# A change to a kernel

A Trainium2 kernel in Tile for eight cores. Each change is traced through the code before it is run; then its result is given, and at the end why.

## The inputs

From the reference program:

~~~python
kernel_name = 'mk_adj_resnorm_d4_adj_r2_09accc'
~~~

The reference program's inputs, by name, type and shape, before any split over the cores:

~~~text
x: bfloat16 [16, 512, 128]
adj: bfloat16 [512, 512]
L0_gnn_node_vec1: bfloat16 [512, 10]
L0_gnn_node_vec2: bfloat16 [10, 512]
L0_gnn_W: bfloat16 [896, 128]
L0_gnn_b: bfloat16 [128]
L1_gnn_W1: bfloat16 [256, 128]
L1_gnn_b1: bfloat16 [256]
L1_gnn_g1: bfloat16 [256]
L1_gnn_be1: bfloat16 [256]
L1_gnn_W2: bfloat16 [128, 256]
L1_gnn_b2: bfloat16 [128]
L1_gnn_g2: bfloat16 [128]
L1_gnn_be2: bfloat16 [128]
L2_gnn_Wg0: bfloat16 [128, 128]
L2_gnn_bg0: bfloat16 [128]
L2_gnn_Wg1: bfloat16 [128, 128]
L2_gnn_bg1: bfloat16 [128]
L2_gnn_Wih: bfloat16 [4, 512, 128]
L2_gnn_Whh: bfloat16 [4, 512, 128]
L2_gnn_bih: bfloat16 [4, 512]
L2_gnn_bhh: bfloat16 [4, 512]
L3_gnn_alpha_train: bfloat16 [512]
L3_gnn_w: bfloat16 [128, 128]
L3_gnn_d: bfloat16 [128]
L3_gnn_fc_in_w: bfloat16 [128, 128]
L3_gnn_fc_in_b: bfloat16 [128]
~~~

## The kernel

This version passes the check below.

~~~python
import math
from contextlib import ExitStack
from concourse import mybir
BF = mybir.dt.bfloat16
F32 = mybir.dt.float32
I32 = mybir.dt.int32
ALU = mybir.AluOpType
ACTF = mybir.ActivationFunctionType
AX = mybir.AxisListType
def input_shard_spec():
    return {"x": (("core_a", "core_b", "hbm"), None, None)}
def kernel(tc, ins, outs):
    nc = tc.nc
    out = outs[0]
    GROUPS = [list(range(8))]
    DT = 1.0 / 8.0
    EPS = 1e-5
    S128 = math.sqrt(128.0)
    V, A, P, TE = nc.vector, nc.scalar, nc.gpsimd, nc.tensor
    mm = nc.tensor.matmul
    GATE = [0, 1, 2, 3]
    with ExitStack() as es:
        sb = es.enter_context(tc.sbuf_pool(name="sb", bufs=1))
        wk = es.enter_context(tc.sbuf_pool(name="wk", bufs=2))
        pp = es.enter_context(tc.psum_pool(name="pp", bufs=1))
        es.enter_context(tc.manual_schedule())
        cnt = [0]
        def T(shape, dt, name):
            return sb.tile(shape, dt, name=name)
        def PS(bank, shape=(128, 512), dt=F32):
            cnt[0] += 1
            return pp.tile(list(shape), dt, name="ps%d" % cnt[0], offset=2048 * bank)
        A_sb = T([128, 4, 512], BF, "A_sb")
        xr = T([128, 2, 4, 128], BF, "xr")
        nv1 = T([128, 4, 10], BF, "nv1")
        nv2 = T([10, 512], BF, "nv2")
        W0 = T([128, 7, 128], BF, "W0")
        W1n = T([128, 2, 128], BF, "W1n")
        W2n = T([128, 256], BF, "W2n")
        Wg0 = T([128, 128], BF, "Wg0")
        Wg1 = T([128, 128], BF, "Wg1")
        Wihn = T([128, 4, 4, 128], BF, "Wihn")
        Whhn = T([128, 3, 4, 128], BF, "Whhn")
        w3 = T([128, 128], BF, "w3")
        fc = T([128, 128], BF, "fc")
        alp = T([128, 4], BF, "alp")
        b8 = T([128, 4, 128], BF, "b8")
        cols = T([128, 12], BF, "cols")
        adjv = ins["adj"].rearrange("(p t) m -> p t m", t=4)
        nc.sync.dma_start(out=nv1[:], in_=ins["L0_gnn_node_vec1"].rearrange("(p t) k -> p t k", t=4))
        nc.scalar.dma_start(out=nv2[:], in_=ins["L0_gnn_node_vec2"][:, :])
        nc.scalar.dma_start(out=alp[:], in_=ins["L3_gnn_alpha_train"].rearrange("(p t) -> p t", t=4))
        nc.sync.dma_start(out=A_sb[:, 0:2, :], in_=adjv[:, 0:2, :])
        nc.scalar.dma_start(out=A_sb[:, 2:4, :], in_=adjv[:, 2:4, :])
        nc.sync.dma_start(out=xr[:], in_=ins["x"].rearrange("b (p t) d -> p b t d", t=4))
        nc.scalar.dma_start(out=W0[:], in_=ins["L0_gnn_W"].rearrange("(k d) o -> d k o", d=128))
        A.preload_act_table_set("natural_log_exp_and_others")
        idn = T([128, 128], BF, "idn")
        ones = T([128, 128], BF, "ones")
        nones = T([128, 1], BF, "nones")
        E4 = T([128, 4, 512], BF, "E4")
        onesw = T([128, 512], BF, "onesw")
        V.memset(idn[:], 0.0)
        V.memset(onesw[:], 1.0)
        V.memset(ones[:], 1.0)
        V.memset(E4[:], 0.0)
        V.memset(nones[:], -1.0)
        V.memset(b8[:], 0.0)
        P.affine_select(out=idn[:], in_=idn[:], compare_op=ALU.not_equal, fill=1.0, base=0,
                        pattern=[[-1, 128]], channel_multiplier=1)
        Cm = T([128, 128], BF, "Cm")
        P.tensor_scalar(Cm[:], idn[:], -1.0 / 128.0, None, ALU.add)
        P.affine_select(out=E4[:], in_=E4[:], compare_op=ALU.not_equal, fill=1.0, base=0,
                        pattern=[[1, 4], [-1, 512]], channel_multiplier=4)
        def col(name, j, n=1):
            nc.sync.dma_start(out=cols[:, j:j + n], in_=ins[name][:].rearrange("(c p) -> p c", p=128))
        col("L0_gnn_b", 0)
        nc.sync.dma_start(out=W1n[:], in_=ins["L1_gnn_W1"].rearrange("(c p) d -> p c d", p=128))
        nc.sync.dma_start(out=W2n[:], in_=ins["L1_gnn_W2"][:, :])
        nc.sync.dma_start(out=w3[:], in_=ins["L3_gnn_w"][:, :])
        col("L3_gnn_d", 9)
        nc.sync.dma_start(out=fc[:], in_=ins["L3_gnn_fc_in_w"][:, :])
        col("L1_gnn_g1", 1, 2)
        col("L1_gnn_be1", 3, 2)
        nc.sync.dma_start(out=Wihn[:], in_=ins["L2_gnn_Wih"].rearrange("q (g m) h -> m q g h", g=4))
        col("L3_gnn_fc_in_b", 10)
        col("L1_gnn_g2", 5)
        col("L1_gnn_be2", 6)
        nc.sync.dma_start(out=Wg0[:], in_=ins["L2_gnn_Wg0"][:, :])
        nc.sync.dma_start(out=Wg1[:], in_=ins["L2_gnn_Wg1"][:, :])
        col("L2_gnn_bg0", 7)
        col("L2_gnn_bg1", 8)
        nc.sync.dma_start(out=b8[0:4], in_=ins["L2_gnn_bih"].rearrange("q (g m) -> g q m", g=4))
        nc.sync.dma_start(out=b8[4:8], in_=ins["L2_gnn_bhh"].rearrange("q (g m) -> g q m", g=4))
        nc.sync.dma_start(out=Whhn[:], in_=ins["L2_gnn_Whh"][1:4].rearrange("q (g m) h -> m q g h", g=4))
        b0c, g1c, be1c, g2c, be2c = cols[:, 0:1], cols[:, 1:3], cols[:, 3:5], cols[:, 5:6], cols[:, 6:7]
        bg0c, bg1c, d3c, fcbc = cols[:, 7:8], cols[:, 8:9], cols[:, 9:10], cols[:, 10:11]
        def bc(ap, n=128):
            return ap.to_broadcast([128, n])
        def rep4(ap, k=4):
            return ap.unsqueeze(1).to_broadcast([ap.shape[0], k, 128])
        def rb(ap):
            return ap.unsqueeze(2).to_broadcast([128, ap.shape[1], 128])
        WihT = T([128, 4, 4, 128], BF, "WihT")
        WhhT = T([128, 3, 4, 128], BF, "WhhT")
        idf = T([128, 128], F32, "idf")
        wTf = T([128, 2, 128], F32, "wTf")
        dcl = T([128, 1], F32, "dcl")
        idc = T([128, 128], F32, "idc")
        M1 = T([128, 128], F32, "M1")
        M2 = T([128, 128], F32, "M2")
        M4 = T([128, 128], F32, "M4")
        Q = T([128, 9, 128], F32, "Q")
        ImM = T([128, 128], F32, "ImM")
        S = T([128, 8, 128], F32, "S")
        Fb = T([128, 9, 128], F32, "Fb")
        G = T([128, 9, 128], BF, "G")
        bin9 = T([128, 9], F32, "bin9")
        Gp = T([128, 9, 128], BF, "Gp")
        Pn = T([128, 4, 512], BF, "Pn")
        P2T = T([128, 4, 512], BF, "P2T")
        P3T = T([128, 4, 512], BF, "P3T")
        alf = T([128, 4], F32, "alf")
        ind = T([128, 4, 256], BF, "ind")
        icol = T([128, 4], BF, "icol")
        Dg0 = T([128, 128], BF, "Dg0")
        ale = T([128, 4], F32, "ale")
        m1c = T([128, 4], F32, "m1c")
        alcb = T([128, 4], BF, "alcb")
        PT = T([128, 4, 512], BF, "PT")
        tmpP = T([128, 4, 512], BF, "tmpP")
        SH = 0.125
        CB = [float(math.comb(8, a)) for a in range(9)]
        def f_tr(W, D, q, bank, eng):
            p = PS(bank, (128, 4, 128), BF)
            for s in range(4):
                TE.transpose(p[:, s, :], W[:, q, GATE[s], :], idn[:])
            return lambda e=eng: e(out=D[:, q], in_=p[:])
        def f_c0():
            P.memset(m1c[:], -1.0)
            P.tensor_copy(out=idf[:], in_=idn[:])
            P.tensor_scalar(idc[:], idf[:], 1.0 - DT, None, ALU.mult)
            P.tensor_scalar(Q[:, 0, :], idf[:], -1.0 / 128.0, None, ALU.add)
            P.tensor_scalar(S[:, 7, :], Q[:, 0, :], DT, None, ALU.mult)
            for a in range(9):
                P.memset(bin9[:, a:a + 1], CB[a] / (128.0 * SH))
        def f_m2():
            p = PS(2, (128, 128))
            mm(p[:], lhsT=wTf[:, 1, :], rhs=wTf[:, 0, :], start=True, stop=True)
            V.scalar_tensor_tensor(out=M1[:], in0=p[:], scalar=DT, in1=idc[:], op0=ALU.mult, op1=ALU.add)
        def f_a():
            p = PS(3, (128, 2, 128))
            mm(p[:, 0, :], lhsT=M1[:], rhs=Q[:, 0, :], start=True, stop=True, skip_group_check=True)
            mm(p[:, 1, :], lhsT=M1[:], rhs=M1[:], start=True, stop=True, skip_group_check=True)
            A.copy(out=Q[:, 1, :], in_=p[:, 0, :])
            A.copy(out=M2[:], in_=p[:, 1, :])
        def f_b():
            p = PS(0, (128, 3, 128))
            mm(p[:, 0:2, :], lhsT=M2[:], rhs=Q[:, 0:2, :], start=True, stop=True, skip_group_check=True)
            mm(p[:, 2, :], lhsT=M2[:], rhs=M2[:], start=True, stop=True, skip_group_check=True)
            def ev():
                A.copy(out=Q[:, 2:4, :], in_=p[:, 0:2, :])
                A.copy(out=M4[:], in_=p[:, 2, :])
            return ev
        def f_c():
            p = PS(0, (128, 4, 128))
            mm(p[:], lhsT=M4[:], rhs=Q[:, 0:4, :], start=True, stop=True)
            return lambda: A.copy(out=Q[:, 4:8, :], in_=p[:])
        def f_d(bank):
            p = PS(bank, (128, 128))
            mm(p[:], lhsT=M4[:], rhs=Q[:, 4, :], start=True, stop=True)
            return lambda: V.tensor_copy(out=Q[:, 8, :], in_=p[:])
        def f_S(a, bank):
            p = PS(bank, (128, 128))
            mm(p[:], lhsT=ImM[:], rhs=S[:, a, :], start=True, stop=True)
            def ev():
                V.scalar_tensor_tensor(out=S[:, a - 1, :], in0=Q[:, 8 - a, :], scalar=DT * CB[a], in1=p[:],
                                       op0=ALU.mult, op1=ALU.add)
                if a == 1:
                    P.tensor_add(out=S[:, 0, :], in0=S[:, 0, :], in1=Q[:, 0, :])
            return ev
        def f_F(i, bank):
            p = PS(bank, (128, 3, 128))
            mm(p[:], lhsT=fc[:], rhs=Qb[:, 3 * i:3 * i + 3, :], start=True, stop=True)
            return lambda eng: eng(out=Fb[:, 3 * i:3 * i + 3, :], in_=p[:])
        def f_G(a):
            if a == 8:
                P.tensor_copy(out=G[:, 8, :], in_=Fb[:, 0, :])
            else:
                P.tensor_scalar(Fb[:, 8 - a, :], Fb[:, 8 - a, :], CB[a], None, ALU.mult)
                P.tensor_add(out=G[:, a, :], in0=Fb[:, 8 - a, :], in1=S[:, a, :])
        betc = T([128, 9], BF, "betc")
        Qb = T([128, 9, 128], BF, "Qb")
        def f_B0(bank):
            p = PS(bank, (128, 9))
            for k in range(9):
                mm(p[:, k:k + 1], lhsT=Qb[:, k, :], rhs=fcbc, start=True, stop=True, skip_group_check=True)
            return lambda: V.tensor_mul(out=betc[:], in0=p[:], in1=bin9[:])
        def f_Gp(i, bank):
            p = PS(bank, (128, 3, 128))
            mm(p[:], lhsT=Cm[:], rhs=G[:, 3 * i:3 * i + 3, :], start=True, stop=False, skip_group_check=True)
            for j in range(3):
                k = 8 - 3 * i - j
                mm(p[:, j, :], lhsT=bc(betc[:, k:k + 1]), rhs=idn[:], start=False, stop=(j == 2),
                   skip_group_check=True)
            return lambda eng: eng(out=Gp[:, 3 * i:3 * i + 3, :], in_=p[:])
        def f_P(dst, src, u, bank, ks=(0, 1, 2, 3), p=None):
            if p is None:
                p = PS(bank)
            for t in ks:
                mm(p[:], lhsT=Pn[:, t, u::4], rhs=src[:, t, :], start=(t == 0), stop=(t == 3))
            if ks[-1] < 3:
                return p
            return lambda eng: eng(out=dst[:, u, :], in_=p[:])
        def f_al():
            P.tensor_scalar(ale[:], ale[:], 1.0, None, ALU.add)
            P.tensor_tensor(out=alf[:], in0=ale[:], in1=m1c[:], op=ALU.pow)
            P.tensor_scalar(alf[:], alf[:], 0.5 * DT, None, ALU.mult)
            P.tensor_copy(out=alcb[:], in_=alf[:])
        def f_ind():
            P.tensor_add(out=icol[:], in0=idn[:, 0:4], in1=idn[:, 4:8])
            for s in range(4):
                P.tensor_copy(out=ind[:, s, :], in_=bc(icol[:, GATE[s]:GATE[s] + 1], 256))
            P.tensor_mul(out=Dg0[:], in0=idn[:], in1=bc(bg0c))
        def f_PT0(u):
            (P if u < 2 else V).tensor_sub(out=tmpP[:, u, :], in0=AT[:, u, :], in1=E4[:, u, :])
        def f_PT(u):
            P.tensor_mul(out=PT[:, u, :], in0=tmpP[:, u, :], in1=al_bc[:])
        def warm(bank, n, w=512):
            p = PS(bank)
            for _ in range(n):
                mm(p[:, 0:w], lhsT=onesw[:, 0:128], rhs=onesw[:, 0:w], start=True, stop=True)
        A.activation(ale[:], alp[:], ACTF.Exp, scale=-1.0)
        f_c0()
        warm(7, 5, 384)
        nv1T = T([10, 4, 128], BF, "nv1T")
        p = PS(0, (128, 4, 128), BF)
        for t in range(4):
            TE.transpose(p[0:10, t, :], nv1[:, t, :], idn[:])
        V.tensor_copy(out=nv1T[:], in_=p[0:10])
        warm(7, 3, 256)
        mx = T([128, 4], F32, "mx")
        nmx = T([128, 4], F32, "nmx")
        ssum = T([128, 4], F32, "ssum")
        zs = []
        for t in range(4):
            p = PS(1 + t)
            mm(p[:], lhsT=nv1T[:, t, :], rhs=nv2[:], start=True, stop=True)
            z = T([128, 512], F32, "z%d" % t)
            V.tensor_scalar(z[:], p[:], 0.0, 0.0, ALU.max, ALU.max, accum_out=mx[:, t:t + 1])
            V.tensor_scalar(nmx[:, t:t + 1], mx[:, t:t + 1], -1.0, None, ALU.mult)
            zs.append(z)
        def expo(t):
            e = wk.tile([128, 512], BF, name="e")
            A.activation(e[:], zs[t][:], ACTF.Exp, bias=nmx[:, t:t + 1], accum_out=ssum[:, t:t + 1])
        AT = T([128, 4, 512], BF, "AT")
        pA = [PS(b, (128, 4, 128), BF) for b in (5, 6, 7, 0)]
        for t in range(4):
            for u in range(4):
                TE.transpose(pA[u][:, t, :], A_sb[:, t, u::4], idn[:])
        def evA(eng, u):
            eng(out=AT[:, u, :].rearrange("q (p t) -> q t p", t=4), in_=pA[u][:])
        expo(0)
        expo(1)
        evA(A.copy, 0)
        expo(2)
        evA(A.copy, 1)
        expo(3)
        evA(V.tensor_copy, 2)
        evA(V.tensor_copy, 3)
        xT = T([128, 2, 512], BF, "xT")
        p = PS(1, (128, 2, 4, 128), BF)
        for b in range(2):
            for t in range(4):
                TE.transpose(p[:, b, t, :], xr[:, b, t, :], idn[:])
        A.copy(out=xT[:, 0, :].rearrange("q (p t) -> q t p", t=4), in_=p[:, 0])
        pxT = p
        def bcast(cl, name, bank, eng):
            p = PS(bank)
            for t in range(4):
                mm(p[:], lhsT=bc(cl[:, t:t + 1]), rhs=E4[:, t, :], start=(t == 0), stop=(t == 3))
            r = T([128, 512], BF, name)
            eng(out=r[:], in_=p[:])
            return r
        wt = T([128, 5, 128], F32, "wt")
        P.tensor_add(out=wt[:, 0, :], in0=W0[:, 0, :], in1=idn[:])
        P.tensor_add(out=wt[:, 1:3, :], in0=W0[:, 1:3, :], in1=W0[:, 3:5, :])
        P.tensor_copy(out=wt[:, 3:5, :], in_=W0[:, 5:7, :])
        dj = T([128, 4, 128], BF, "dj")
        for t in range(4):
            P.tensor_mul(out=dj[:, t, :], in0=A_sb[:, t, t::4], in1=idn[:])
        P.tensor_scalar(dcl[:], d3c, 0.0, 1.0, ALU.max, ALU.min)
        wm = T([128, 5], F32, "wm")
        V.tensor_reduce(out=wm[:], in_=wt[:], op=ALU.add, axis=AX.X)
        V.tensor_scalar(wm[:], wm[:], -1.0 / 128.0, None, ALU.mult)
        Wc = T([128, 5, 128], BF, "Wc")
        P.tensor_tensor(out=Wc[:], in0=wt[:], in1=rb(wm[:]), op=ALU.add)
        AE = T([128, 4, 512], BF, "AE")
        for u in range(3):
            P.tensor_add(out=AE[:, u, :], in0=AT[:, u, :], in1=E4[:, u, :])
        rs = T([128, 4], F32, "rs")
        V.reciprocal(rs[:], ssum[:])
        a4 = T([128, 4], BF, "a4")
        V.tensor_mul(out=a4[:], in0=ssum[:], in1=rs[:])
        V.tensor_copy(out=xT[:, 1, :].rearrange("q (p t) -> q t p", t=4), in_=pxT[:, 1])
        s_bc = T([128, 512], BF, "s_bc")
        p = PS(2)
        for u in range(4):
            mm(p[:], lhsT=ones[:], rhs=AT[:, u, :], start=(u == 0), stop=(u == 3))
        A.copy(out=s_bc[:], in_=p[:])
        pd = PS(4, (128, 4))
        for t in range(4):
            for u in range(4):
                mm(pd[:, t:t + 1], lhsT=AT[:, u, t::4], rhs=ones[:, 0:1], start=(u == 0), stop=False)
            for u in range(4):
                mm(pd[:, t:t + 1], lhsT=A_sb[:, u, t::4], rhs=ones[:, 0:1], start=False, stop=False)
            mm(pd[:, t:t + 1], lhsT=dj[:, t, :], rhs=nones[:], start=False, stop=True)
        a_bc = bcast(a4, "a_bc", 3, A.copy)
        p_m1 = PS(1, (128, 128), BF)
        TE.transpose(p_m1[:], w3[:], idn[:])
        lnd = T([128, 4], F32, "lnd")
        dinv = T([128, 4], F32, "dinv")
        dinvb = T([128, 4], BF, "dinvb")
        A.activation(lnd[:], pd[:], ACTF.Ln, bias=1.0)
        A.activation(dinvb[:], lnd[:], ACTF.Exp, scale=-0.5)
        A.activation(dinv[:], lnd[:], ACTF.Exp, scale=-0.5)
        A.copy(out=wTf[:, 0, :], in_=p_m1[:])
        A.mul(wTf[:, 1, :], p_m1[:], dcl[:, 0:1])
        scl = T([128, 4, 2, 512], BF, "scl")
        for b in range(2):
            V.tensor_mul(out=scl[:, 0, b], in0=xT[:, b], in1=s_bc[:])
            V.tensor_mul(out=scl[:, 1, b], in0=scl[:, 0, b], in1=s_bc[:])
        f_PT0(2)
        f_PT0(3)
        for b in range(2):
            V.tensor_mul(out=scl[:, 2, b], in0=xT[:, b], in1=a_bc[:])
            V.tensor_mul(out=scl[:, 3, b], in0=scl[:, 2, b], in1=a_bc[:])
            if b == 0:
                V.tensor_add(out=AE[:, 3, :], in0=AT[:, 3, :], in1=E4[:, 3, :])
        x1 = T([128, 2, 4, 128], BF, "x1")
        x1d = T([128, 2, 4, 128], BF, "x1d")
        pl0 = [PS(5, (128, 4, 128)), PS(6, (128, 4, 128))]
        for b in range(2):
            mm(pl0[b][:], lhsT=bc(b0c), rhs=rep4(Cm[:]), start=True, stop=False, skip_group_check=True)
        def l0mm(b, ks):
            for k in ks:
                for t in range(4):
                    src = xT[:, b, t::4] if k == 0 else scl[:, k - 1, b, t::4]
                    mm(pl0[b][:, t, :], lhsT=src, rhs=Wc[:, k, :], start=False, stop=(t == 3 and k == 4),
                       skip_group_check=True)
        l0mm(0, (0,))
        l0mm(1, (0,))
        di_bc = bcast(dinvb, "di_bc", 7, A.copy)
        l0mm(0, (1, 2, 3, 4))
        l0mm(1, (1, 2, 3, 4))
        AH = T([128, 4, 512], BF, "AH")
        for u in (2, 3):
            P.tensor_mul(out=AH[:, u, :], in0=AE[:, u, :], in1=di_bc[:])
        V.tensor_mul(out=AH[:, 0:2, :], in0=AE[:, 0:2, :], in1=di_bc[:].unsqueeze(1).to_broadcast([128, 2, 512]))
        f_m2()
        P.tensor_sub(out=ImM[:], in0=idf[:], in1=M1[:])
        f_ind()
        f_al()
        W12T = T([128, 4, 128], BF, "W12T")
        p = PS(0, (128, 4, 128), BF)
        for j, s in enumerate([W1n[:, 0, :], W1n[:, 1, :], W2n[:, 0:128], W2n[:, 128:256]]):
            TE.transpose(p[:, j, :], s, idn[:])
        pW12 = p
        def sumsq(p, n, eng, name):
            if eng is A:
                ss = T([128, n], F32, "ss" + name)
                for t in range(n):
                    j2 = wk.tile([128, 128], BF, name="j2a")
                    A.activation(j2[:], p[:, t, :], ACTF.Square, accum_out=ss[:, t:t + 1])
                return ss[:], 1.0 / 128.0
            st = T([128, n, 6], F32, "st" + name)
            mv = T([128, n, 2], F32, "mv" + name)
            for t in range(n):
                V.bn_stats(out=st[:, t, :], in_=p[:, t, :])
            for t in range(n):
                V.bn_aggr(out=mv[:, t, :], in_=st[:, t, :])
            return mv[:, :, 1], 1.0
        def rstd_act(r, ss, scale, n, name):
            l = wk.tile([128, n], F32, name="ln" + name)
            A.activation(l[:], ss, ACTF.Ln, scale=scale, bias=EPS)
            A.activation(r, l[:], ACTF.Exp, scale=-0.5)
        r0 = [T([128, 4], F32, "rl0_%d" % b) for b in range(2)]
        rd0 = [T([128, 4], F32, "rdl0_%d" % b) for b in range(2)]
        ss = [sumsq(pl0[0], 4, A, "l0"), sumsq(pl0[1], 4, V, "l0")]
        for b in range(2):
            rstd_act(r0[b][:], *ss[b], 4, "l0%d" % b)
            V.tensor_mul(out=rd0[b][:], in0=r0[b][:], in1=dinv[:])
            V.tensor_tensor(out=x1d[:, b], in0=pl0[b][:], in1=rb(rd0[b][:]), op=ALU.mult)
        A.copy(out=W12T[:], in_=pW12[:])
        f_a()
        warm(1, 4)
        snd1 = T([128, 2, 3], F32, "snd1")
        snd2 = T([128, 1, 3], F32, "snd2")
        P.memset(snd1[:], 1.0)
        P.memset(snd2[:], 1.0)
        for u in range(2):
            f_PT0(u)
        agT = T([128, 2, 512], BF, "agT")
        pag = [PS(7), PS(0)]
        h1p = {}
        st1 = T([128, 2, 2, 6], F32, "st1")
        def agg1(b, us):
            for u in us:
                mm(pag[b][:], lhsT=x1d[:, b, u, :], rhs=AH[:, u, :], start=(u == 0), stop=(u == 3))
        def w1mm(b):
            for c in range(2):
                p = PS(3 + 2 * b + c)
                mm(p[:], lhsT=W12T[:, c, :], rhs=agT[:, b, :], start=True, stop=True)
                V.bn_stats(out=st1[:, c, b, :], in_=p[:])
                h1p[b, c] = p
        for b in range(2):
            V.tensor_tensor(out=x1[:, b], in0=pl0[b][:], in1=rb(r0[b][:]), op=ALU.mult)
        agg1(0, range(4))
        A.copy(out=agT[:, 0, :], in_=pag[0][:])
        agg1(1, range(3))
        w1mm(0)
        agg1(1, (3,))
        A.copy(out=agT[:, 1, :], in_=pag[1][:])
        evS = f_S(7, 1)
        w1mm(1)
        for c in range(2):
            V.bn_aggr(out=snd1[:, c, 1:3], in_=st1[:, c, :, :])
        def send(snd, n, name):
            rcv = T([128, 8, n, 3], F32, name)
            with tc.collective(replica_groups=GROUPS, shared_outs=[rcv[:]], sems=1) as cc:
                inc = cc.remote_dma_broadcast_einops(rcv[:].rearrange("p r c k -> p r (c k)"),
                                                     snd[:].rearrange("p c k -> p (c k)"),
                                                     remote_sem=cc.sems[0], repeat="R p f -> S p R f")
                cc.wait_inc(cc.sems[0], inc, acquire=[rcv[:]])
            return rcv
        def bn_scale(rcv, n, gam, bet, name, mid):
            mv = T([128, n, 2], F32, name + "mv")
            for c in range(n):
                V.bn_aggr(out=mv[:, c, :], in_=rcv[:, :, c, :])
            mid()
            rstd = T([128, n], F32, name + "r")
            l = T([128, n], F32, name + "l")
            A.activation(l[:], mv[:, :, 1], ACTF.Ln, bias=EPS)
            A.activation(rstd[:], l[:], ACTF.Exp, scale=-0.5)
            sc = T([128, n], F32, name + "sc")
            nsc = T([128, n], F32, name + "nsc")
            sh = T([128, n], F32, name + "sh")
            V.scalar_tensor_tensor(out=nsc[:], in0=rstd[:], scalar=-1.0, in1=gam, op0=ALU.mult, op1=ALU.mult)
            V.tensor_mul(out=sc[:], in0=rstd[:], in1=gam)
            for c in range(n):
                V.scalar_tensor_tensor(out=sh[:, c:c + 1], in0=mv[:, c, 0:1], scalar=nsc[:, c:c + 1],
                                       in1=bet[:, c:c + 1], op0=ALU.mult, op1=ALU.add)
            return sc, sh
        for t in range(2):
            P.tensor_sub(out=A_sb[:, t, t::4], in0=A_sb[:, t, t::4], in1=idn[:])
        rcv1 = send(snd1, 2, "rcv1")
        for t in range(2, 4):
            P.tensor_sub(out=A_sb[:, t, t::4], in0=A_sb[:, t, t::4], in1=idn[:])
        def f_Pn(t, eng):
            if eng is A:
                A.mul(Pn[:, t, :], A_sb[:, t, :], alf[:, t:t + 1])
            else:
                V.tensor_scalar(Pn[:, t, :], A_sb[:, t, :], alf[:, t:t + 1], None, ALU.mult)
        evS()
        f_b()()
        al_bc = bcast(alcb, "al_bc", 2, A.copy)
        for u in range(4):
            f_PT(u)
        evS = f_S(6, 1)
        evt1 = f_tr(Wihn, WihT, 1, 7, A.copy)
        evt = f_tr(Wihn, WihT, 2, 2, A.copy)
        f_Pn(0, V)
        f_Pn(1, V)
        def mid1():
            evS()
        sc1, sh1 = bn_scale(rcv1, 2, g1c, be1c, "e1", mid1)
        evt1()
        P.tensor_copy(out=Qb[:, 0:4], in_=Q[:, 0:4])
        oT = T([128, 2, 512], BF, "oT")
        st2 = T([128, 2, 6], F32, "st2")
        hh = T([128, 2, 2, 512], BF, "hh")
        hl = T([128, 2, 512], BF, "hl")
        po = [PS(7), PS(1)]
        for b in range(2):
            A.activation(hh[:, b, 0, :], h1p[b, 0][:], ACTF.Relu, bias=sh1[:, 0:1], scale=sc1[:, 0:1])
            V.tensor_scalar(hl[:, b, :], h1p[b, 1][:], sc1[:, 1:2], sh1[:, 1:2], ALU.mult, ALU.add)
            V.tensor_scalar(hh[:, b, 1, :], hl[:, b, :], 0.0, None, ALU.max)
            for c in range(2):
                mm(po[b][:], lhsT=W12T[:, 2 + c, :], rhs=hh[:, b, c, :], start=(c == 0), stop=(c == 1))
            if b == 0:
                fc_ev = f_c()
                evt()
        fc_ev()
        f_Pn(2, A)
        f_Pn(3, A)
        evS = f_S(5, 0)
        for b in range(2):
            V.bn_stats(out=st2[:, b, :], in_=po[b][:])
            A.copy(out=oT[:, b, :], in_=po[b][:])
        V.bn_aggr(out=snd2[:, 0, 1:3], in_=st2[:])
        rcv2 = send(snd2, 1, "rcv2")
        evS()
        px2a = [PS(3, (128, 2, 128)), PS(7, (128, 2, 128))]
        px2b = PS(5, (128, 4, 128))
        for h in range(2):
            mm(px2a[h][:], lhsT=idn[:], rhs=x1[:, 0, 2 * h:2 * h + 2], start=True, stop=False, skip_group_check=True)
        mm(px2b[:], lhsT=idn[:], rhs=x1[:, 1], start=True, stop=False, skip_group_check=True)
        evS = f_S(4, 0)
        evt0 = f_tr(Wihn, WihT, 0, 1, A.copy)
        evP = [f_P(P2T, PT, 0, 4)]
        pP = f_P(P2T, PT, 1, 2, (0, 1))
        P.tensor_copy(out=Qb[:, 4:8], in_=Q[:, 4:8])
        def mid2():
            evS()
        sc2, sh2 = bn_scale(rcv2, 1, g2c, be2c, "e2", mid2)
        SC = T([128, 128], BF, "SC")
        DC = T([128, 128], BF, "DC")
        V.tensor_scalar(SC[:], Cm[:], sc2[:, 0:1], None, ALU.mult)
        V.tensor_scalar(DC[:], Cm[:], sh2[:, 0:1], None, ALU.mult)
        evt0()
        evP[0](A.copy)
        x2 = T([128, 2, 4, 128], BF, "x2")
        for t in range(4):
            mm(px2a[t // 2][:, t % 2, :], lhsT=oT[:, 0, t::4], rhs=SC[:], start=False, stop=False,
               skip_group_check=True)
        for h in range(2):
            mm(px2a[h][:], lhsT=ones[:], rhs=rep4(DC[:], 2), start=False, stop=True, skip_group_check=True)
        for t in range(4):
            mm(px2b[:, t, :], lhsT=oT[:, 1, t::4], rhs=SC[:], start=False, stop=False, skip_group_check=True)
        mm(px2b[:], lhsT=ones[:], rhs=rep4(DC[:]), start=False, stop=True, skip_group_check=True)
        evP.append(f_P(P2T, PT, 1, 2, (2, 3), pP))
        evS = f_S(3, 0)
        evd = f_d(1)
        pP = f_P(P2T, PT, 2, 6, (0, 1))
        st2x = T([128, 8, 6], F32, "st2x")
        mv2x = T([128, 8, 2], F32, "mv2x")
        r2x = T([128, 8], F32, "r2x")
        mh = T([128, 4], F32, "mh")
        P.memset(mh[:], -0.5)
        for t in range(2):
            j2 = wk.tile([128, 128], BF, name="j2a")
            A.activation(j2[:], px2a[0][:, t, :], ACTF.Square, scale=1.0 / S128, accum_out=mv2x[:, t, 1:2])
            V.bn_stats(out=st2x[:, 2 + t, :], in_=px2a[1][:, t, :])
        for t in (2, 3):
            V.bn_aggr(out=mv2x[:, t, :], in_=st2x[:, t, :])
        l2x = T([128, 4], F32, "l2x")
        A.activation(l2x[:], mv2x[:, 0:4, 1], ACTF.Ln, bias=EPS)
        A.activation(r2x[:, 0:4], l2x[:], ACTF.Exp, scale=-0.5)
        A.preload_act_table_set("sigmoid_and_others")
        for h in range(2):
            sl = slice(2 * h, 2 * h + 2)
            V.tensor_tensor(out=x2[:, 0, sl], in0=px2a[h][:], in1=rb(r2x[:, sl]), op=ALU.mult)
        for t in range(4):
            V.bn_stats(out=st2x[:, 4 + t, :], in_=px2b[:, t, :])
        for t in range(4):
            V.bn_aggr(out=mv2x[:, 4 + t, :], in_=st2x[:, 4 + t, :])
        evd()
        evS()
        P.tensor_scalar(l2x[:], mv2x[:, 4:8, 1], EPS, None, ALU.add)
        P.tensor_tensor(out=r2x[:, 4:8], in0=l2x[:], in1=mh[:], op=ALU.pow)
        VC = V.tensor_copy
        hT = T([128, 2, 512], BF, "hT")
        HB = T([128, 2, 512], BF, "HB")
        ag = T([128, 2, 512], BF, "ag")
        h1 = T([128, 2, 512], BF, "h1")
        gr = T([128, 2, 4, 128], BF, "gr")
        gp = {}
        def ev_v(dst, src, relu):
            V.tensor_scalar(dst, src, 0.0, None, ALU.max) if relu else VC(out=dst, in_=src)
        def ev_a(dst, src, relu):
            A.activation(dst, src, ACTF.Relu if relu else ACTF.Copy)
        HF = (slice(0, 256), slice(256, 512))
        def g1h(h, bank):
            p = PS(bank, (128, 256))
            for u in range(4):
                mm(p[:], lhsT=x2[:, 0, u, :], rhs=AT[:, u, HF[h]], start=(u == 0), stop=(u == 3))
            (ev_v if h else ev_a)(ag[:, 0, HF[h]], p[:], False)
        def g2p(h, bank):
            p = PS(bank, (128, 256))
            gp["g2", h] = p
            mm(p[:], lhsT=Dg0[:], rhs=s_bc[:, HF[h]], start=True, stop=False)
        def g2h(h):
            p = gp["g2", h]
            mm(p[:], lhsT=Wg0[:], rhs=ag[:, 0, HF[h]], start=False, stop=True)
            (ev_v if h else ev_a)(h1[:, 0, HF[h]], p[:], True)
        def g3p(h, bank):
            p = PS(bank, (128, 2, 128))
            gp["g3", h] = p
            mm(p[:], lhsT=bc(bg1c), rhs=rep4(idn[:], 2), start=True, stop=False, skip_group_check=True)
        def g3h(h):
            p = gp["g3", h]
            for t in range(2):
                mm(p[:, t, :], lhsT=h1[:, 0, 2 * h + t::4], rhs=Wg1[:], start=False, stop=(t == 1),
                   skip_group_check=True)
            (ev_v if h else ev_a)(gr[:, 0, 2 * h:2 * h + 2], p[:], False)
        def g4h(h, bank):
            p = PS(bank, (128, 256))
            for u in range(4):
                mm(p[:], lhsT=gr[:, 0, u, :], rhs=AT[:, u, HF[h]], start=(u == 0), stop=(u == 3))
            (ev_v if h else ev_a)(hT[:, 0, HF[h]], p[:], True)
        def g1(us, bank, ev=None):
            if us[0] == 0:
                gp[1] = PS(bank)
            for u in us:
                mm(gp[1][:], lhsT=x2[:, 1, u, :], rhs=AT[:, u, :], start=(u == 0), stop=(u == 3))
            if us[-1] == 3:
                ev(ag[:, 1, :], gp[1][:], False)
        def g2(bank, ev):
            p = PS(bank)
            mm(p[:], lhsT=Dg0[:], rhs=s_bc[:], start=True, stop=False)
            mm(p[:], lhsT=Wg0[:], rhs=ag[:, 1, :], start=False, stop=True)
            ev(h1[:, 1, :], p[:], True)
        def g3(bank, ev):
            p = PS(bank, (128, 4, 128))
            mm(p[:], lhsT=bc(bg1c), rhs=rep4(idn[:]), start=True, stop=False, skip_group_check=True)
            for t in range(4):
                mm(p[:, t, :], lhsT=h1[:, 1, t::4], rhs=Wg1[:], start=False, stop=(t == 3), skip_group_check=True)
            ev(gr[:, 1], p[:], False)
        def g4(bank, ev):
            p = PS(bank)
            for u in range(4):
                mm(p[:], lhsT=gr[:, 1, u, :], rhs=AT[:, u, :], start=(u == 0), stop=(u == 3))
            ev(hT[:, 1, :], p[:], True)
        units = []
        for b in range(2):
            us = []
            for half in range(2):
                sl = slice(256 * half, 256 * half + 256)
                us.append(dict(q=0, k=0, n=256, x=hT[:, b, sl], dst=HB[:, b, sl], last=True))
            for q, n, e in ((1, 256, 512), (2, 170, 510), (3, 128, 512)):
                for k in range(q + 1):
                    us.append(dict(q=q, k=k, n=n, x=HB[:, b, k:e:q + 1], dst=HB[:, b, q:e:q + 1], last=(k == q)))
            units.append(us)
        NU = len(units[0])
        def slots(k):
            return ((0, 0), (1, 1), (2, 2), (3, 3)) if k else ((0, 0), (1, 3), (2, 2))
        def pre(b, i):
            if i >= NU:
                return
            u = units[b][i]
            n, q, k = u["n"], u["q"], u["k"]
            if q < 3:
                g = PS(4 * b + 2 * (i % 2), (128, 4, 256))
            else:
                g = PS(4 * b + 2 + i % 2, (128, 4, 128))
            u["g"] = g
            if k:
                parts = ((slice(0, 4), slice(0, 4)),) if q == 3 else ((slice(0, 2), slice(0, 2)), (slice(2, 4), slice(2, 4)))
            elif q == 3:
                parts = ((slice(0, 2), slice(0, 4, 3)), (slice(2, 3), slice(2, 3)))
            else:
                parts = ((slice(0, 2), slice(0, 4, 3)), (slice(2, 3), slice(2, 3)))
            for m, (d, s) in enumerate(parts):
                mm(g[:, d, 0:n], lhsT=b8[:, q, :], rhs=ind[:, s, 0:n], start=(m == 0 or q < 3), stop=False,
                   skip_group_check=True)
            if k > 0:
                for j, w in slots(k):
                    mm(g[:, j, 0:n], lhsT=WihT[:, q, w, :], rhs=u["x"], start=False, stop=False, skip_group_check=True)
        def rec(b, i):
            u = units[b][i]
            g, n, q, k = u["g"], u["n"], u["q"], u["k"]
            for j, w in slots(k):
                if k:
                    mm(g[:, j, 0:n], lhsT=WhhT[:, q - 1, w, :], rhs=units[b][i - 1]["h"], start=False,
                       stop=True, skip_group_check=True)
                else:
                    mm(g[:, j, 0:n], lhsT=WihT[:, q, w, :], rhs=u["x"], start=False, stop=True, skip_group_check=True)
        def gates(b, i):
            u = units[b][i]
            g, n, k = u["g"], u["n"], u["k"]
            gt = wk.tile([128, 256], BF, name="gt%d" % b)
            sg = wk.tile([128, 3, 256], BF, name="sg%d" % b)
            u["o"] = sg[:, 2 if k else 1, 0:n]
            A.activation(sg[:, 0:2, 0:n], g[:, 0:2, 0:n], ACTF.Sigmoid)
            A.activation(gt[:, 0:n], g[:, 2, 0:n], ACTF.Tanh)
            c = wk.tile([128, 256], BF, name="c%d" % b)
            u["c"] = c
            if k:
                fcv = wk.tile([128, 256], BF, name="fc%d" % b)
                V.tensor_mul(out=fcv[:, 0:n], in0=sg[:, 1, 0:n], in1=units[b][i - 1]["c"][:, 0:n])
                V.tensor_mul(out=c[:, 0:n], in0=sg[:, 0, 0:n], in1=gt[:, 0:n])
                V.tensor_add(out=c[:, 0:n], in0=c[:, 0:n], in1=fcv[:, 0:n])
            else:
                V.tensor_mul(out=c[:, 0:n], in0=sg[:, 0, 0:n], in1=gt[:, 0:n])
        def osig(b, i):
            u = units[b][i]
            if u["k"] and "od" not in u:
                u["od"] = True
                A.activation(u["o"], u["g"][:, 3, 0:u["n"]], ACTF.Sigmoid)
        def outp(b, i):
            u = units[b][i]
            g, n = u["g"], u["n"]
            osig(b, i)
            tcn = wk.tile([128, 256], BF, name="tc%d" % b)
            A.activation(tcn[:, 0:n], u["c"][:, 0:n], ACTF.Tanh)
            if u["last"]:
                V.tensor_mul(out=u["dst"], in0=u["o"], in1=tcn[:, 0:n])
            else:
                h = wk.tile([128, 256], BF, name="h%d" % b)
                V.tensor_mul(out=h[:, 0:n], in0=u["o"], in1=tcn[:, 0:n])
                u["h"] = h[:, 0:n]
        x3 = T([128, 2, 4, 128], BF, "x3")
        x3T = T([128, 2, 4, 128], BF, "x3T")
        st3 = T([128, 2, 4, 6], F32, "st3")
        mv3 = T([128, 2, 4, 2], F32, "mv3")
        ve3 = T([128, 2, 4], F32, "ve3")
        r3 = T([128, 2, 4], F32, "r3")
        p3 = {}
        def l_mm(b, ts, bank):
            p = PS(bank, (128, len(ts), 128))
            for i, t in enumerate(ts):
                p3[b, t] = p[:, i, :]
                mm(p[:, i, :], lhsT=idn[:], rhs=x2[:, b, t, :], start=(i == 0), stop=False, skip_group_check=True)
                mm(p[:, i, :], lhsT=HB[:, b, t::4], rhs=Cm[:], start=False, stop=(i == len(ts) - 1),
                   skip_group_check=True)
        def l_st(b, ts):
            for t in ts:
                V.bn_stats(out=st3[:, b, t, :], in_=p3[b, t])
        def l_ag(b, ts):
            for t in ts:
                V.bn_aggr(out=mv3[:, b, t, :], in_=st3[:, b, t, :])
            sl = slice(ts[0], ts[-1] + 1)
            P.tensor_scalar(ve3[:, b, sl], mv3[:, b, sl, 1], EPS, None, ALU.add)
            P.tensor_tensor(out=r3[:, b, sl], in0=ve3[:, b, sl], in1=mh[:, 0:len(ts)], op=ALU.pow)
        def l_no(b, ts):
            for t in ts:
                V.tensor_scalar(x3[:, b, t, :], p3[b, t], r3[:, b, t:t + 1], SH, ALU.mult, ALU.add)
        def l_tr(b, ts, bank, eng):
            p = PS(bank, (128, len(ts), 128), BF)
            for i, t in enumerate(ts):
                TE.transpose(p[:, i, :], x3[:, b, t, :], idn[:])
            return lambda e=eng: e(out=x3T[:, b, ts[0]:ts[-1] + 1, :], in_=p[:])
        fin = T([128, 2, 4, 128], BF, "fin")
        every = T([128, 8, 2, 4, 128], BF, "every")
        outv = out.rearrange("(r b) (p t) d -> b p r t d", b=2, t=4)
        Zs = {}
        yT = T([128, 2, 2, 512], BF, "yT")
        yp = {}
        hp = {}
        def y_mm(b, us, banks, js=(0, 1)):
            for j in js:
                M = (PT, P2T)[j]
                if us[0] == 0:
                    yp[b, j] = PS(banks[j])
                for u in us:
                    mm(yp[b, j][:], lhsT=x3[:, b, u, :], rhs=M[:, u, :], start=(u == 0), stop=(u == 3))
        def y_ev(b, j, eng):
            eng(out=yT[:, b, j, :], in_=yp[b, j][:])
        def h_g(b, s, banks):
            ps = [PS(k, (128, 2, 128)) for k in banks]
            hp[b, s] = ps
            for j in range(3):
                for t in range(4):
                    lhsT = x3T[:, b, t, :] if j == 0 else yT[:, b, j - 1, t::4]
                    mm(ps[t // 2][:, t % 2, :], lhsT=lhsT, rhs=Gp[:, s + j, :], start=(j == 0 and t % 2 == 0),
                       stop=(s == 6 and j == 2 and t % 2 == 1), skip_group_check=True)
        def h_p(b, s):
            ps = hp[b, s]
            order = [(u, t) for u in (0, 1) for t in range(4)]
            order += [(u, t) for t in range(4) for u in (2, 3)]
            for u, t in order:
                mm(ps[t // 2][:, t % 2, :], lhsT=P3T[:, u, t::4], rhs=Zs[b][:, u, :], start=False,
                   stop=(u == 3 and t % 2 == 1), skip_group_check=True)
        def h_ev(b, s):
            Z = wk.tile([128, 4, 128], BF, name="Z%d" % b)
            A.copy(out=Z[:, 0:2, :], in_=hp[b, s][0][:])
            VC(out=Z[:, 2:4, :], in_=hp[b, s][1][:])
            Zs[b] = Z
        def final_st(b):
            ps = hp[b, 0]
            return [sumsq(ps[0], 2, A, "f0%d" % b), sumsq(ps[1], 2, V, "f1%d" % b)]
        def final(b, ss):
            ps = hp[b, 0]
            for h in range(2):
                rf = T([128, 2], F32, "rf%d%d" % (b, h))
                rstd_act(rf[:], *ss[h], 2, "f%d" % h)
                V.tensor_tensor(out=fin[:, b, 2 * h:2 * h + 2, :], in0=ps[h][:], in1=rb(rf[:]), op=ALU.mult)
            with tc.collective(replica_groups=GROUPS, shared_outs=[every[:, :, b]], sems=1) as cc:
                inc = cc.remote_dma_broadcast_einops(every[:, :, b].rearrange("p r t d -> p r (t d)"),
                                                     fin[:, b].rearrange("p t d -> p (t d)"),
                                                     remote_sem=cc.sems[0], repeat="R p f -> S p R f")
                cc.wait_inc(cc.sems[0], inc, acquire=[every[:, :, b]])
            for hf in range(2):
                rr = slice(4 * hf, 4 * hf + 4)
                (nc.sync if hf == 0 or b == 0 else nc.scalar).dma_start(out=outv[b][:, rr], in_=every[:, rr, b])
        T012, T3 = (0, 1, 2), (3,)
        R4 = (0, 1, 2, 3)
        P.tensor_copy(out=Qb[:, 8], in_=Q[:, 8])
        g1h(0, 3)
        g1h(1, 7)
        g2p(0, 4)
        g2p(1, 2)
        evP[1](A.copy)
        g2h(0)
        g2h(1)
        evP2 = f_P(P2T, PT, 2, 6, (2, 3), pP)
        pre(0, 0)
        V.tensor_tensor(out=x2[:, 1], in0=px2b[:], in1=rb(r2x[:, 4:8]), op=ALU.mult)
        evP2(A.copy)
        g3p(0, 3)
        g3p(1, 7)
        g3h(0)
        g3h(1)
        g1((0, 1), 6)
        pre(0, 1)
        g4h(0, 4)
        g4h(1, 5)
        rec(0, 0)
        g1((2, 3), 6, ev_v)
        rec(0, 1)
        gates(0, 0)
        gates(0, 1)
        ev0 = f_F(0, 7)
        ev1 = f_F(1, 4)
        evS = f_S(2, 5)
        outp(0, 0)
        outp(0, 1)
        g2(6, ev_a)
        evS()
        ev0(VC)
        ev1(VC)
        for a in range(8, 2, -1):
            if a != 3:
                f_G(a)
        evt0 = f_tr(Whhn, WhhT, 0, 5, VC)
        pre(0, 2)
        evt0()
        rec(0, 2)
        gates(0, 2)
        g3(6, ev_a)
        pre(0, 3)
        evS = f_S(1, 5)
        ev2 = f_F(2, 4)
        evP3 = f_P(P2T, PT, 3, 7)
        outp(0, 2)
        evS()
        ev2(VC)
        for a in range(3, -1, -1):
            f_G(a)
        rec(0, 3)
        evB0 = f_B0(5)
        gates(0, 3)
        osig(0, 3)
        evP3(A.copy)
        g4(6, ev_a)
        evt1 = f_tr(Whhn, WhhT, 1, 4, VC)
        outp(0, 3)
        evB0()
        evt1()
        evt3 = f_tr(Wihn, WihT, 3, 7, VC)
        evt3()
        pre(0, 4)
        pre(1, 0)
        rec(1, 0)
        gates(1, 0)
        rec(0, 4)
        gates(0, 4)
        pre(0, 5)
        outp(1, 0)
        outp(0, 4)
        evt2 = f_tr(Whhn, WhhT, 2, 7, VC)
        evt2()
        pre(1, 1)
        rec(1, 1)
        gates(1, 1)
        pP3 = {}
        for i in range(5, NU):
            j = i - 3
            rec(0, i)
            gates(0, i)
            if i == 5:
                outp(1, 1)
                pre(1, 2)
            rec(1, j)
            gates(1, j)
            pre(0, i + 1)
            pre(1, j + 1)
            evg = []
            if i == 7:
                evg.append(f_Gp(2, 1))
                pP3[0] = f_P(P3T, P2T, 0, 0, (0, 1))
            if i == 8:
                l_mm(0, T012, 1)
                evg.append(f_P(P3T, P2T, 0, 0, (2, 3), pP3[0]))
            if i == 9:
                pP3[1] = f_P(P3T, P2T, 1, 0, (0, 1))
            if i == 10:
                evg.append(f_P(P3T, P2T, 1, 0, (2, 3), pP3[1]))
                l_no(0, T012)
                ev = l_tr(0, T012, 1, A.copy)
                l_mm(1, T012, 5)
            outp(0, i)
            outp(1, j)
            if i == 8:
                l_st(0, T012)
            if i == 9:
                l_ag(0, T012)
            for e in evg:
                e(VC)
        ev()
        l_mm(0, T3, 2)
        l_st(0, T3)
        l_ag(0, T3)
        rec(1, 8)
        gates(1, 8)
        pre(1, 9)
        evg = f_Gp(1, 4)
        pP3[2] = f_P(P3T, P2T, 2, 0, (0, 1))
        y_mm(0, T012, (3, 1), (0,))
        l_st(1, T012)
        outp(1, 8)
        l_ag(1, T012)
        evg(A.copy)
        l_no(0, T3)
        rec(1, 9)
        gates(1, 9)
        pre(1, 10)
        evP = f_P(P3T, P2T, 2, 0, (2, 3), pP3[2])
        y_mm(0, T012, (3, 1), (1,))
        ev = l_tr(0, T3, 2, A.copy)
        outp(1, 9)
        ev()
        evP(VC)
        l_no(1, T012)
        y_mm(0, T3, (3, 1))
        rec(1, 10)
        gates(1, 10)
        y_ev(0, 0, A.copy)
        y_ev(0, 1, VC)
        evg = f_Gp(0, 4)
        evP = f_P(P3T, P2T, 3, 0)
        h_g(0, 6, (2, 7))
        outp(1, 10)
        A.preload_act_table_set("natural_log_exp_and_others")
        evP(VC)
        h_ev(0, 6)
        evg(A.copy)
        h_g(0, 3, (1, 3))
        l_mm(1, T3, 6)
        l_st(1, T3)
        l_ag(1, T3)
        ev = l_tr(1, T012, 5, A.copy)
        ev()
        h_p(0, 3)
        y_mm(1, T012, (0, 4))
        l_no(1, T3)
        h_ev(0, 3)
        y_mm(1, T3, (0, 4))
        ev = l_tr(1, T3, 5, A.copy)
        ev()
        y_ev(1, 0, A.copy)
        y_ev(1, 1, VC)
        h_g(0, 0, (2, 7))
        h_g(1, 6, (1, 3))
        h_p(0, 0)
        h_ev(1, 6)
        ss = final_st(0)
        h_g(1, 3, (5, 6))
        h_p(1, 3)
        final(0, ss)
        h_ev(1, 3)
        h_g(1, 0, (0, 4))
        h_p(1, 0)
        final(1, final_st(1))
~~~

## The check

Each version is built for the chip and then run in the instruction-level simulator with its race detector on. The run must end, and the outputs must be finite and agree with the reference within bounds. A version can fail by a data race, a semaphore race, a deadlock, NaN or inf, wrong values, a read of memory that it has not written, or a refusal by the build. The simulator fills memory that was never written with NaN and refuses most reads of bytes that still belong to an earlier tile. Tile gives a tile its slot at its first write; tiles of one tag take their slots in the order in which the code first writes them, while other ready work may be reordered; a deadlock over slots is found when the kernel is built.

## Change 1, to the kernel above

~~~diff
--- before.py
+++ after.py
@@ -469,6 +469,7 @@
         evS = f_S(6, 1)
         evt1 = f_tr(Wihn, WihT, 1, 7, A.copy)
         evt = f_tr(Wihn, WihT, 2, 2, A.copy)
+        warm(0, 4)
         f_Pn(0, V)
         f_Pn(1, V)
         def mid1():
@@ -487,9 +488,8 @@
             V.tensor_scalar(hh[:, b, 1, :], hl[:, b, :], 0.0, None, ALU.max)
             for c in range(2):
                 mm(po[b][:], lhsT=W12T[:, 2 + c, :], rhs=hh[:, b, c, :], start=(c == 0), stop=(c == 1))
-            if b == 0:
-                fc_ev = f_c()
-                evt()
+        fc_ev = f_c()
+        evt()
         fc_ev()
         f_Pn(2, A)
         f_Pn(3, A)
@@ -508,7 +508,6 @@
         evS = f_S(4, 0)
         evt0 = f_tr(Wihn, WihT, 0, 1, A.copy)
         evP = [f_P(P2T, PT, 0, 4)]
-        pP = f_P(P2T, PT, 1, 2, (0, 1))
         P.tensor_copy(out=Qb[:, 4:8], in_=Q[:, 4:8])
         def mid2():
             evS()
@@ -528,10 +527,9 @@
         for t in range(4):
             mm(px2b[:, t, :], lhsT=oT[:, 1, t::4], rhs=SC[:], start=False, stop=False, skip_group_check=True)
         mm(px2b[:], lhsT=ones[:], rhs=rep4(DC[:]), start=False, stop=True, skip_group_check=True)
-        evP.append(f_P(P2T, PT, 1, 2, (2, 3), pP))
+        evP.append(f_P(P2T, PT, 1, 2))
         evS = f_S(3, 0)
         evd = f_d(1)
-        pP = f_P(P2T, PT, 2, 6, (0, 1))
         st2x = T([128, 8, 6], F32, "st2x")
         mv2x = T([128, 8, 2], F32, "mv2x")
         r2x = T([128, 8], F32, "r2x")
@@ -554,8 +552,6 @@
             V.bn_stats(out=st2x[:, 4 + t, :], in_=px2b[:, t, :])
         for t in range(4):
             V.bn_aggr(out=mv2x[:, 4 + t, :], in_=st2x[:, 4 + t, :])
-        evd()
-        evS()
         P.tensor_scalar(l2x[:], mv2x[:, 4:8, 1], EPS, None, ALU.add)
         P.tensor_tensor(out=r2x[:, 4:8], in0=l2x[:], in1=mh[:], op=ALU.pow)
         VC = V.tensor_copy
@@ -789,93 +785,99 @@
         g1h(0, 3)
         g1h(1, 7)
         g2p(0, 4)
+        evP[1](A.copy)
         g2p(1, 2)
-        evP[1](A.copy)
         g2h(0)
         g2h(1)
-        evP2 = f_P(P2T, PT, 2, 6, (2, 3), pP)
-        pre(0, 0)
-        V.tensor_tensor(out=x2[:, 1], in0=px2b[:], in1=rb(r2x[:, 4:8]), op=ALU.mult)
-        evP2(A.copy)
+        evd()
+        evS()
+        P.tensor_copy(out=Qb[:, 8], in_=Q[:, 8])
         g3p(0, 3)
         g3p(1, 7)
+        V.tensor_tensor(out=x2[:, 1], in0=px2b[:], in1=rb(r2x[:, 4:8]), op=ALU.mult)
+        pre(0, 0)
         g3h(0)
         g3h(1)
         g1((0, 1), 6)
-        pre(0, 1)
         g4h(0, 4)
         g4h(1, 5)
+        pre(0, 1)
         rec(0, 0)
         g1((2, 3), 6, ev_v)
         rec(0, 1)
         gates(0, 0)
         gates(0, 1)
-        ev0 = f_F(0, 7)
-        ev1 = f_F(1, 4)
-        evS = f_S(2, 5)
+        pP = f_P(P2T, PT, 2, 7, (0, 1))
         outp(0, 0)
         outp(0, 1)
         g2(6, ev_a)
-        evS()
+        evP2 = f_P(P2T, PT, 2, 7, (2, 3), pP)
+        ev0 = f_F(0, 4)
+        ev1 = f_F(1, 5)
+        evP2(A.copy)
         ev0(VC)
         ev1(VC)
         for a in range(8, 2, -1):
-            if a != 3:
-                f_G(a)
-        evt0 = f_tr(Whhn, WhhT, 0, 5, VC)
+            f_G(a)
         pre(0, 2)
-        evt0()
         rec(0, 2)
         gates(0, 2)
+        evt0 = f_tr(Whhn, WhhT, 0, 4, VC)
+        evS = f_S(2, 5)
+        evt0()
+        evS()
         g3(6, ev_a)
         pre(0, 3)
-        evS = f_S(1, 5)
-        ev2 = f_F(2, 4)
-        evP3 = f_P(P2T, PT, 3, 7)
         outp(0, 2)
-        evS()
-        ev2(VC)
-        for a in range(3, -1, -1):
-            f_G(a)
         rec(0, 3)
-        evB0 = f_B0(5)
         gates(0, 3)
         osig(0, 3)
-        evP3(A.copy)
         g4(6, ev_a)
-        evt1 = f_tr(Whhn, WhhT, 1, 4, VC)
+        evB0 = f_B0(5)
+        ev2 = f_F(2, 4)
+        evB0()
+        evt1 = f_tr(Whhn, WhhT, 1, 7, VC)
+        evP3 = f_P(P2T, PT, 3, 6, (0, 1))
         outp(0, 3)
-        evB0()
+        ev2(A.copy)
         evt1()
-        evt3 = f_tr(Wihn, WihT, 3, 7, VC)
-        evt3()
+        f_G(2)
+        f_G(1)
         pre(0, 4)
+        rec(0, 4)
+        gates(0, 4)
+        evP3 = f_P(P2T, PT, 3, 6, (2, 3), evP3)
         pre(1, 0)
         rec(1, 0)
         gates(1, 0)
-        rec(0, 4)
-        gates(0, 4)
         pre(0, 5)
+        outp(0, 4)
+        evP3(A.copy)
         outp(1, 0)
-        outp(0, 4)
-        evt2 = f_tr(Whhn, WhhT, 2, 7, VC)
-        evt2()
+        rec(0, 5)
         pre(1, 1)
         rec(1, 1)
+        gates(0, 5)
         gates(1, 1)
+        outp(0, 5)
         pP3 = {}
         for i in range(5, NU):
             j = i - 3
-            rec(0, i)
-            gates(0, i)
             if i == 5:
                 outp(1, 1)
                 pre(1, 2)
+                pre(0, 6)
+            else:
+                rec(0, i)
+                gates(0, i)
+                pre(0, i + 1)
             rec(1, j)
             gates(1, j)
-            pre(0, i + 1)
             pre(1, j + 1)
             evg = []
+            if i == 5:
+                evt3 = f_tr(Wihn, WihT, 3, 2, VC)
+                evt3()
             if i == 7:
                 evg.append(f_Gp(2, 1))
                 pP3[0] = f_P(P3T, P2T, 0, 0, (0, 1))
@@ -889,8 +891,15 @@
                 l_no(0, T012)
                 ev = l_tr(0, T012, 1, A.copy)
                 l_mm(1, T012, 5)
-            outp(0, i)
+            if i > 5:
+                outp(0, i)
             outp(1, j)
+            if i == 6:
+                evS = f_S(1, 2)
+                evt2 = f_tr(Whhn, WhhT, 2, 0, VC)
+                evS()
+                f_G(0)
+                evt2()
             if i == 8:
                 l_st(0, T012)
             if i == 9:
~~~

### Trace

Step 1. The hunks, in order:
- `warm(0, 4)` is added after `evt`. It writes a PSUM tile on bank 0.
- `fc_ev = f_c()` (bank 0) and `evt()` (reads bank 2) move out of the `b == 0` branch to after the loop.
- The early half of `f_P(P2T, PT, 1, 2, ...)` goes, and the later call becomes a whole `f_P(P2T, PT, 1, 2)`. `pP` for u=2 on bank 6 goes from here.
- `evd()` and `evS()` leave the place after the `bn_aggr` loop.
- In the main sequence, `evP[1]` precedes `g2p(1, 2)`. `evd()`, `evS()` and a `P.tensor_copy(out=Qb[:, 8], in_=Q[:, 8])` are placed after `g2h(1)`. The u=2 product uses bank 7 and u=3 bank 6. `f_F`, `f_S(2)`, `f_B0`, `f_tr` and the `pre`/`rec`/`gates` calls are reordered, with `rec(0, 5)` and `outp(0, 5)` ahead of the loop.
- In the loop, `evt3` (bank 2) runs at i=5, and `f_S(1, 2)`, `evt2` (bank 0) and `f_G(0)` at i=6.

Step 2. Bank 0 at `warm(0, 4)`. Its previous tile is `f_b`'s, whose two `A.copy` reads are issued by `f_b()()`. The warm tile has no reader, and the next tile is `f_c`'s, on the same PE queue. Operands are `onesw`, set by `V.memset(onesw[:], 1.0)`. Nothing here can block.

Step 3. `f_c` and `evt` after the loop. `po = [PS(7), PS(1)]`: bank 7 was emptied by `evt1()` and bank 1 by `mid1`'s `evS()`. `evt` holds bank 2 until after the loop, and nothing between takes bank 2. `fc_ev()` still precedes `f_S(5, 0)`, whose `ev` reads Q[3] and which reuses bank 0. Order holds.

Step 4. `f_P(P2T, PT, 1, 2)` with default `ks`: t=0 has start, t=3 has stop, and `ks[-1] < 3` is false, so a lambda is returned, as `evP[1](A.copy)` requires. Bank 2 was emptied by `evt()`. The call `evP[1](A.copy)` now comes before the new bank 2 tile of `g2p(1, 2)`. Sound.

Step 5. Moving `evd()`: who writes Q[:, 8, :], and who reads it? Writers of `Q`: `f_c0` writes index 0, `f_a` index 1, `f_b` 2:4, `f_c` 4:8. Index 8 has one writer, `V.tensor_copy(out=Q[:, 8, :], in_=p[:])`, inside the lambda that `f_d` returns. It is issued only by `evd()`.

Readers: the passing kernel has `P.tensor_copy(out=Qb[:, 8], in_=Q[:, 8])` between `R4 = (0, 1, 2, 3)` and `g1h(0, 3)`. Does the diff remove it? The last hunk starts at old line 789 with the context lines `g1h(0, 3)`, `g1h(1, 7)`, `g2p(0, 4)`, so the copy lies just above it. The hunk before ends near `VC = V.tensor_copy`. The line changes of the earlier hunks are +1, -1, -1, -1, -2, which sum to -4 and match 789 to 785. No hidden hunk deletes the line, so it remains.

The new text therefore holds two such copies: the old one before `g1h(0, 3)`, and the added one after `evd()` and `evS()`.

Step 6. Is the old copy held behind `evd()` by anything? This SBUF read's data dependencies come from writes traced before it, and no write of Q[:, 8, :] is traced before this one. The later `evd()` write is instead ordered after this read. Could an unrelated wait delay it? Even so, `evd()` must follow the read. So on every schedule GpSimd reads 128 × 128 fp32 values of `Q` that nothing has written, which the simulator holds as NaN.

The second copy overwrites Qb[:, 8] before `f_F(2, 4)` and `f_B0(5)` read it, so the bad bytes do not reach the output. The read itself remains.

Step 7. Might the build stop earlier, on a deadlock over banks? With each queue in order:
- `pre(0, 0)` takes banks 0 and 1 after `evS()` and `evd()`. On VectorE these follow only evacuations of `g1h(1)` and `g2h(1)`, whose matmuls precede `pre(0, 0)` on PE.
- `g4h(1, 5)` waits for the x2[:, 1] read of `px2b`, which is issued before it.
- `pre(0, 1)` takes 2 and 3 after `g2h(1)` and `g3h(0)` are evacuated.
- `f_P(..., 2, 7, ...)` takes 7 after `g3h(1)`'s evacuation.
- `f_F(0, 4)` and `f_F(1, 5)` follow the `g4h` evacuations. `evt0` (4) and `f_S(2, 5)` follow `ev0` and `ev1`.
- `f_B0(5)` follows `evS()`, `f_F(2, 4)` follows `evt0()`, `f_tr` on 7 follows `evP2`, and the u=3 product on 6 follows `g4`'s evacuation.
- `pre(1, 0)` (4, 5) follows `ev2(A.copy)` and `evB0()`. `pre(1, 1)` (6, 7) follows `evP3(A.copy)` and `evt1()`.
No cycle appears.

Step 8. Loop trips. At i=5, `rec(0, 5)` and `outp(0, 5)` are already done. `pre(0, 6)` takes 0 and 1 after unit 4's gates and `osig`, and `evt3` takes 2 after unit 5's `osig` inside `outp(0, 5)`. At i=6, `rec(0, 6)` finds unit 5's `h`, `pre(0, 7)` takes bank 3, `f_S(1, 2)` follows `evt3()`, and `evt2` on 0 follows `outp(0, 6)`. At i=7, `pre(0, 8)` takes 2 after `evS()`, and `f_Gp(2, 1)` takes 1. At i=10 the `i > 5` guard passes and `outp(0, 10)` runs as in the old loop.

Weights are in time: WhhT[0] before `rec(0, 3)`, WhhT[1] before `rec(0, 5)`, WihT[3] before `rec(0, 7)`, WhhT[2] before `rec(0, 8)`.

Step 9. The S and G chain. `f_S(3)` writes S[2] and `f_S(2)` writes S[1], both before `f_G(2)` and `f_G(1)`. `f_S(1)` writes S[0] before `f_G(0)` at i=6. `f_G(3)` uses Fb[5] from `ev1` and S[3] from `mid2`. All are written before use, and `f_Gp(0, 4)` comes much later.

Step 10. Weighing. The reordered banks and recurrences close. One fault is certain on every schedule: the retained Qb[:, 8] copy reads Q[:, 8, :] ahead of its only writer. Its result is overwritten, so wrong final values are unlikely. The Trainium skill does not say how a simulator reports such a read. By the check's wording, a read of never-written memory is a failure of its own, met before any NaN could spread. The forecast is a failure on that read.

Verdict before the run: it reads memory that it has not written, or goes out of bounds (chance of passing: 7 in 100).

### Result

The version read memory that it had not written, or went out of bounds.

~~~text
concourse.bass_interp.WorkerFailure: Worker process crashed during simulation: 1 (exit code 1), 2 (exit code 1), 3 (exit code 1), 5 (exit code 1), 6 (exit code 1), 7 (exit code 1), 8 (exit code 1)
Worker 1 raised RuntimeError: Attempt to read data for sbuf tensor Q_176 (id: 37) accessed memory that's uninitialized
(The other workers' errors are in this exception's `raised`, and on stderr.)
~~~

## Trying a fix

Step 6 found it. Worker 1's `Q_176` (id: 37) is tile `Q`; its unwritten bytes are index 8, read by the retained `P.tensor_copy(out=Qb[:, 8], in_=Q[:, 8])` before `g1h(0, 3)`. Only that copy must go, since the one after `evd()` supplies Qb[:, 8].

~~~diff
--- before.py
+++ after.py
@@ -782,5 +782,4 @@
         T012, T3 = (0, 1, 2), (3,)
         R4 = (0, 1, 2, 3)
-        P.tensor_copy(out=Qb[:, 8], in_=Q[:, 8])
         g1h(0, 3)
         g1h(1, 7)
~~~

The one remaining copy is traced after `evd()` writes Q[:, 8, :], so it waits for VectorE, and it precedes `f_F(2, 4)` and `f_B0(5)`, the first readers of Qb[:, 8]. No tile, bank or matmul is added. The risk is a fault later in the reordered gate sequence that the first stop hid; a recount of banks 0 to 7, of the recurrences and of the S and G chain shows none. Chance of passing: 90 in 100.

The patched version passed the check.

The pass confirms that the one copy left, behind `evd()`, supplies Qb[:, 8], and that no fault the checker sees was hidden behind the first; the patched version was not run on a chip. The patch cures the fault: it removes the bad read and adds no order. It gives up no part of the change. Moving `evd()` back above the old copy would also serve, but would undo a line of the change.

## Why change 1 failed

The rule comes from the code: Q[:, 8, :] has one writer, issued only by `evd()`, and a read traced ahead of the only write has nothing to wait for. In the passing kernel the old position of `evd()`, ahead of the copy above `g1h(0, 3)`, protected it.

On a chip, by the code, the stale bytes would land only in `Qb[:, 8]`, which the second copy rewrites before `f_F(2, 4)` and `f_B0(5)` read it. Only the checker objects (not run).

The trace in hindsight. The forecast was right. Steps 5 and 6 decided it. The inference from the hunk offsets, -4 and 789 to 785, recounts correctly, and the line that the patch removed confirms that the old copy was still there.

Two details are false, and neither bears on the forecast. Step 5 calls the hunk at old line 789 the last one; another hunk follows it, at old line 889, but it lies below the copy and leaves the -4 as it is. Step 8 names unit 4's `osig`, which issues nothing because that unit has k = 0; its bank numbers recount as right.

The pass of the patched version settles, for the checker, that the bank order of steps 7 and 8 and the chain of step 9 hold.

To carry over. When a change moves a deferred evacuation later, check that no reader that needs its result is left ahead of it, even where a copy of that reader is added behind it; a read ahead of the only writer of a slice has nothing to wait for.
